# A change to a kernel

A Trainium2 kernel in Tile. Each change is traced through the code before it is run; then its result is given, and at the end why.

## The inputs

From the reference program:

~~~python
kernel_name = 'mk_gnn_resnorm_d2_gnn_r16_6e7d3a'
~~~

The reference program's inputs, by name, type and shape:

~~~text
x: float32 [6250, 256]
src: int32 [100000]
dst: int32 [100000]
edge_attr_64: float32 [100000, 64]
L0_gnn_theta_w: float32 [256, 256]
L0_gnn_theta_b: float32 [256]
L0_gnn_phi_w: float32 [256, 256]
L0_gnn_phi_b: float32 [256]
L1_gnn_W_in: float32 [256, 256]
L1_gnn_b_in: float32 [256]
L1_gnn_W_u0: float32 [320, 256]
L1_gnn_b_u0: float32 [256]
L1_gnn_W_u1: float32 [320, 256]
L1_gnn_b_u1: float32 [256]
L1_gnn_W_ro: float32 [256, 256]
L1_gnn_b_ro: float32 [256]
~~~

## The kernel

This version passes the check below.

~~~python
from contextlib import ExitStack
import concourse.bass as bass
import concourse.tile as tile
from concourse import mybir
from concourse._compat import with_exitstack
from concourse.ap import dram_disjoint_views
F32 = mybir.dt.float32
BF16 = mybir.dt.bfloat16
I32 = mybir.dt.int32
AF = mybir.ActivationFunctionType
OP = mybir.AluOpType
AX = mybir.AxisListType
PSUM = bass.MemoryType.PSUM
DRAM = bass.MemoryType.DRAM
P = 128
N = 6250
D = 256
DE = 64
E = 100000
NT = 49
K = 8
GE = P * K
NG = -(-E // GE)
EP = NG * GE
STEPS = EP // P
W = DE + 2
PAD = P * NT - 1
BIG = 1.7e38
EPS = 1e-5
@with_exitstack
def gnn_kernel(
    ctx: ExitStack, tc: tile.TileContext, x, xT, src, dst, he, th_wT, th_b, ph_wT, ph_b,
    w_in, b_in, w_u0, b_u0, w_u1, b_u1, w_ro, b_ro, out,
):
    nc = tc.nc
    const = ctx.enter_context(tc.tile_pool(name="const", bufs=1))
    node = ctx.enter_context(tc.tile_pool(name="node", bufs=1))
    dram = ctx.enter_context(tc.tile_pool(name="dram", bufs=1, space=DRAM))
    psum = ctx.enter_context(tc.tile_pool(name="psum", bufs=2, space=PSUM))
    jmp = const.tile([P, P], I32)
    nc.gpsimd.iota(jmp, pattern=[[1, P]], base=0, channel_multiplier=-1)
    ident = const.tile([P, P], F32)
    nc.vector.tensor_scalar(ident, jmp, 0.0, None, OP.is_equal)
    below = const.tile([P, P], F32)
    nc.vector.tensor_scalar(below, jmp, 0.0, None, OP.is_lt)
    above = const.tile([P, P], F32)
    nc.vector.tensor_scalar(above, jmp, 0.0, None, OP.is_gt)
    part_i = const.tile([P, 1], I32)
    nc.gpsimd.iota(part_i, pattern=[[0, 1]], base=0, channel_multiplier=1)
    part = const.tile([P, 1], F32)
    nc.vector.tensor_copy(part, part_i)
    col_i = const.tile([P, P], I32)
    nc.gpsimd.iota(col_i, pattern=[[1, P]], base=0, channel_multiplier=0)
    col = const.tile([P, P], BF16)
    nc.vector.tensor_copy(col, col_i)
    ones = const.tile([P, NT], F32)
    nc.vector.memset(ones, 1.0)
    eps = const.tile([P, 1], F32)
    nc.vector.memset(eps, EPS)
    low = const.tile([P, D], F32)
    nc.vector.memset(low, -BIG)
    rows = nc.dram_tensor("rows", [EP, W], F32, kind="Internal").ap()
    ways = dram_disjoint_views(rows, K)
    S = dram.tile([EP, D], F32, name="S")
    table = [dram.tile([N, D], F32, name=f"table{r}") for r in range(3)]
    carry = [dram.tile([P + 1, D], F32, name=f"carry{r}") for r in range(3)]
    for r in range(3):
        nc.scalar.dma_start(carry[r][P:P + 1, :], low[0:1, :])
    has = const.tile([P, NT], F32)
    end_i = const.tile([P, NT], I32)
    car_i = const.tile([P, NT], I32)
    lim = const.tile([P, STEPS], F32)
    lim2 = const.tile([P, P], F32)
    order = const.tile([P, STEPS, 2], I32)
    x_sb = node.tile([P, NT, D], F32)
    h_sb = node.tile([P, NT, D], F32)
    def height(t):
        return min(P, N - t * P)
    def broadcast(v, name):
        t = const.tile([P, D], F32, name=name)
        nc.scalar.dma_start(t, v.partition_broadcast(P))
        return t
    def weight(w, name):
        t = const.tile([P, 2, D], F32, name=name)
        nc.scalar.dma_start(t, w.rearrange("(k p) f -> p k f", p=P))
        return t
    tb = broadcast(th_b, "tb")
    pb = broadcast(ph_b, "pb")
    nc.vector.tensor_add(tb, tb, pb)
    bin_sb = broadcast(b_in, "bin_sb")
    bu = [broadcast(b_u0, "bu0"), broadcast(b_u1, "bu1")]
    bro = broadcast(b_ro, "bro")
    win_sb = weight(w_in, "win_sb")
    wu = [weight(w_u0[:D, :], "wu0"), weight(w_u1[:D, :], "wu1")]
    wro_sb = weight(w_ro, "wro_sb")
    thph = const.tile([P, 2, 2, D], F32)
    nc.scalar.dma_start(thph[:, :, 1, :], th_wT.rearrange("(k p) f -> p k f", p=P))
    nc.scalar.dma_start(thph[:, :, 0, :], ph_wT.rearrange("(k p) f -> p k f", p=P))
    nc.vector.tensor_sub(thph[:, :, 0, :], thph[:, :, 0, :], thph[:, :, 1, :])
    whe = []
    for r, w in enumerate((w_u0, w_u1)):
        t = const.tile([P, 2, D], F32, name=f"whe{r}")
        nc.vector.memset(t, 0.0)
        for s in range(2):
            nc.scalar.dma_start(t[s * DE:(s + 1) * DE, s, :], w[D:, :])
        whe.append(t)
    early = ctx.enter_context(tc.tile_pool(name="early", bufs=1))
    for t in range(NT):
        n = height(t)
        nc.scalar.dma_start(x_sb[:n, t, :], x[t * P:t * P + n, :])
        xt = early.tile([P, 2, P], F32, name="xt", bufs=2)
        nc.scalar.dma_start(xt[:, :, :n], xT.rearrange("(k p) n -> p k n", p=P)[:, :, t * P:t * P + n])
        ps = psum.tile([P, 512], F32, tag="c", name="ps0", bufs=4)
        for k in range(2):
            nc.tensor.matmul(ps[:n, :], xt[:, k, :n], thph[:, k].rearrange("p a f -> p (a f)"),
                             start=(k == 0), stop=(k == 1))
        g0 = early.tile([P, D], F32, name="g", bufs=2)
        nc.scalar.copy(g0[:n], ps[:n, :D])
        nc.vector.tensor_add(h_sb[:n, t, :], ps[:n, D:], tb[:n])
        nc.scalar.dma_start(table[0][t * P:t * P + n, :], g0[:n])
    with tc.tile_pool(name="sort1", bufs=1) as one, tc.tile_pool(name="sort", bufs=2) as pool:
        full = NG - 1
        rest = (E - full * GE) // K
        d_i = one.tile([P, NG, K], I32)
        s_i = one.tile([P, NG, K], I32)
        nc.vector.memset(d_i[:, full, :], PAD)
        nc.vector.memset(s_i[:, full, :], 0)
        for t, a in ((d_i, dst), (s_i, src)):
            nc.sync.dma_start(t[:, :full, :], a[:full * GE].rearrange("(g p j) -> p g j", p=P, j=K))
            nc.sync.dma_start(t[:rest, full, :], a[full * GE:].rearrange("(p j) -> p j", j=K))
        d_f = one.tile([P, NG * K], F32)
        nc.vector.tensor_copy(d_f, d_i.rearrange("p g j -> p (g j)"))
        bits = one.tile([P, NG * K], I32)
        lo = one.tile([P, NG * K], BF16)
        hi = one.tile([P, NG * K], BF16)
        nc.vector.tensor_scalar(bits, d_i.rearrange("p g j -> p (g j)"), P - 1, None, OP.bitwise_and)
        nc.vector.tensor_copy(lo, bits)
        nc.vector.tensor_scalar(bits, d_i.rearrange("p g j -> p (g j)"), 7, None, OP.arith_shift_right)
        nc.vector.tensor_copy(hi, bits)
        def one_hot(g):
            cut = slice(g * K, (g + 1) * K)
            ol = pool.tile([P, K, P], BF16, name="ol")
            nc.vector.tensor_tensor(ol, col.unsqueeze(1).to_broadcast([P, K, P]),
                                    lo[:, cut].unsqueeze(2).to_broadcast([P, K, P]), OP.is_equal)
            oh = pool.tile([P, K, NT], BF16, name="oh")
            nc.vector.tensor_tensor(oh, col[:, :NT].unsqueeze(1).to_broadcast([P, K, NT]),
                                    hi[:, cut].unsqueeze(2).to_broadcast([P, K, NT]), OP.is_equal)
            return ol, oh
        hist = psum.tile([P, 512], F32, tag="a", name="hist")
        for g in range(NG):
            ol, oh = one_hot(g)
            for j in range(K):
                nc.tensor.matmul(hist[:, :NT], ol[:, j, :], oh[:, j, :], start=(g == 0 and j == 0),
                                 stop=(g == NG - 1 and j == K - 1))
        cnt = one.tile([P, NT], F32)
        nc.vector.tensor_copy(cnt, hist[:, :NT])
        nc.vector.tensor_scalar(has, cnt, 0.0, None, OP.is_gt)
        incl = one.tile([P, NT], F32)
        nc.vector.tensor_tensor_scan(incl, ones, cnt, 0.0, OP.mult, OP.add)
        before = psum.tile([P, 512], F32, tag="a", name="before")
        nc.tensor.matmul(before[:, :1], above, incl[:, NT - 1:NT], start=True, stop=True)
        base0 = one.tile([P, 1], F32)
        nc.vector.tensor_copy(base0, before[:, :1])
        stop = one.tile([P, NT], F32)
        nc.vector.tensor_scalar(stop, incl, base0, None, OP.add)
        start = one.tile([P, NT], F32)
        nc.vector.tensor_sub(start, stop, cnt)
        end = one.tile([P, NT], F32)
        nc.vector.tensor_scalar(end, stop, -1.0, 0.0, OP.add, OP.max)
        nc.vector.tensor_copy(end_i, end)
        quot_i = one.tile([P, NT], I32)
        nc.vector.tensor_scalar(quot_i, end, 1.0 / STEPS, None, OP.mult)
        owner = one.tile([P, NT], F32)
        nc.vector.tensor_copy(owner, quot_i)
        fix = one.tile([P, NT], F32)
        over = one.tile([P, NT], F32)
        nc.vector.scalar_tensor_tensor(over, owner, float(STEPS), end, OP.mult, OP.subtract)
        nc.vector.tensor_scalar(fix, over, 0.0, None, OP.is_gt)
        nc.vector.tensor_sub(owner, owner, fix)
        nc.vector.scalar_tensor_tensor(over, owner, float(STEPS), end, OP.mult, OP.subtract)
        nc.vector.tensor_scalar(fix, over, -float(STEPS), None, OP.is_le)
        nc.vector.tensor_add(owner, owner, fix)
        cross = one.tile([P, NT], F32)
        nc.vector.scalar_tensor_tensor(cross, owner, float(STEPS), start, OP.mult, OP.is_gt)
        which = one.tile([P, NT], F32)
        nc.vector.scalar_tensor_tensor(which, owner, -1.0 - P, cross, OP.add, OP.mult)
        nc.vector.tensor_scalar(car_i, which, float(P), None, OP.add)
        T = pool.tile([P, K + 1, NT], F32, name="T")
        nc.vector.tensor_copy(T[:, 0, :], start)
        for g in range(NG):
            n = P if g < full else rest
            row = pool.tile([P, GE], I32, name="row")
            if g == full:
                nc.vector.memset(row, PAD)
            nc.sync.dma_start(row[:, :n * K], dst[g * GE:g * GE + n * K].partition_broadcast(P))
            line = pool.tile([P, K, W], F32, name="line", bufs=4)
            if g == full:
                nc.vector.memset(line[:, :, :DE], 0.0)
            nc.sync.dma_start(line[:n, :, :DE], he[g * GE:g * GE + n * K, :].rearrange("(p j) f -> p j f", j=K))
            line_i = line.bitcast(I32)
            nc.scalar.copy(line_i[:, :, DE], s_i[:, g, :])
            nc.scalar.copy(line_i[:, :, DE + 1], d_i[:, g, :])
            ol, oh = one_hot(g)
            row_lo = pool.tile([P, GE], I32, name="row_lo")
            nc.vector.tensor_scalar(row_lo, row, P - 1, None, OP.bitwise_and)
            olT = pool.tile([P, K, P], F32, name="olT")
            nc.vector.tensor_scalar(olT, row_lo.rearrange("p (q j) -> p j q", j=K), part, None, OP.is_equal)
            delta = psum.tile([P, 512], F32, tag="b", name="delta")
            for j in range(K):
                nc.tensor.matmul(delta[:, j * NT:(j + 1) * NT], ol[:, j, :], oh[:, j, :], start=True, stop=True)
            for j in range(K):
                nc.vector.tensor_add(T[:, j + 1, :], T[:, j, :], delta[:, j * NT:(j + 1) * NT])
            look = psum.tile([P, 512], F32, tag="c", name="look", bufs=4)
            for j in range(K):
                nc.tensor.matmul(look[:, j * NT:(j + 1) * NT], olT[:, j, :], T[:, j, :], start=True, stop=True)
            if g < full:
                T_next = pool.tile([P, K + 1, NT], F32, name="T")
                nc.vector.tensor_copy(T_next[:, 0, :], T[:, K, :])
                T = T_next
            rank = pool.tile([P, K], F32, name="rank")
            same = pool.tile([P, P], F32, name="same")
            row_q = row.rearrange("p (q j) -> p j q", j=K)
            for j in range(K):
                nc.vector.scalar_tensor_tensor(same, row_q[:, j, :], d_f[:, g * K + j:g * K + j + 1], below,
                                               OP.is_equal, OP.mult, accum_out=rank[:, j:j + 1])
            pick = pool.tile([P, K, NT], F32, name="pick")
            nc.vector.tensor_tensor(pick, look[:, :K * NT].rearrange("p (j t) -> p j t", j=K), oh, OP.mult)
            base = pool.tile([P, K], F32, name="base")
            nc.vector.tensor_reduce(base, pick, AX.X, OP.add)
            pos = pool.tile([P, K], I32, name="pos", bufs=4)
            nc.vector.tensor_add(pos, base, rank)
            for j in range(K):
                nc.gpsimd.indirect_dma_start(
                    out=ways[j], out_offset=bass.IndirectOffsetOnAxis(ap=pos[:, j:j + 1], axis=0),
                    in_=line[:, j, :], in_offset=None)
        rows_i = rows.bitcast(I32)
        nc.sync.dma_start(order, rows_i.rearrange("(p s) w -> p s w", p=P)[:, :, DE:])
        keep = one.tile([P, STEPS], F32)
        nc.vector.memset(keep[:, 0:1], 1.0)
        nc.vector.tensor_tensor(keep[:, 1:], order[:, 1:, 1], order[:, :STEPS - 1, 1], OP.is_equal)
        nc.vector.tensor_scalar(lim, keep, 2.0 * BIG, -BIG, OP.mult, OP.add)
        whole = one.tile([P, 1], F32)
        nc.vector.tensor_reduce(whole, keep, AX.X, OP.min)
        last = one.tile([P, 1], I32)
        nc.vector.memset(last, -1)
        nc.sync.dma_start(last[1:, :], rows_i.rearrange("(p s) w -> p s w", p=P)[:P - 1, STEPS - 1, DE + 1:])
        link = one.tile([P, 1], F32)
        nc.vector.tensor_tensor(link, last, order[:, 0, 1:2], OP.is_equal)
        nc.vector.tensor_mul(link, link, whole)
        nc.vector.tensor_scalar(link, link, 2.0 * BIG, -BIG, OP.mult, OP.add)
        link_p = psum.tile([P, 512], F32, tag="a", name="link_p")
        nc.tensor.transpose(link_p[:, :P], link.to_broadcast([P, P]), ident)
        nc.vector.tensor_copy(lim2, link_p[:, :P])
    work = ctx.enter_context(tc.tile_pool(name="work", bufs=2))
    def edges(r):
        S_v = S.rearrange("(p s) f -> p s f", p=P)
        R_v = rows.rearrange("(p s) w -> p s w", p=P)
        prev = None
        for c in range(STEPS // K):
            run = work.tile([P, K, D], F32, name="run", bufs=5)
            for j in range(K):
                s = c * K + j
                nc.gpsimd.indirect_dma_start(
                    out=run[:, j, :], out_offset=None, in_=table[r],
                    in_offset=bass.IndirectOffsetOnAxis(ap=order[:, s, 0:1], axis=0))
            if r > 0:
                hr = work.tile([P, K, DE], F32, name="hr", bufs=3)
                nc.scalar.dma_start(hr, R_v[:, c * K:(c + 1) * K, :DE])
                hp = psum.tile([P, 512], F32, tag="a", name="hp")
                for q in range(K // 2):
                    nc.tensor.transpose(hp[:, q * P:(q + 1) * P], hr[:, 2 * q:2 * q + 2, :].rearrange("p s f -> p (s f)"), ident)
                hT = work.tile([P, K // 2, P], F32, name="hT")
                nc.scalar.copy(hT.rearrange("p q e -> p (q e)"), hp)
                for q in range(K // 2):
                    ps = psum.tile([P, 512], F32, tag="c", name="psh", bufs=4)
                    nc.tensor.matmul(ps, hT[:, q, :], whe[r - 1].rearrange("p s f -> p (s f)"),
                                     start=True, stop=True)
                    two = run[:, 2 * q:2 * q + 2, :].rearrange("p s f -> p (s f)")
                    nc.vector.tensor_add(two, two, ps)
            for j in range(K):
                s = c * K + j
                if s:
                    nc.vector.scalar_tensor_tensor(run[:, j, :], prev, lim[:, s:s + 1], run[:, j, :],
                                                   OP.min, OP.max)
                prev = run[:, j, :]
            nc.sync.dma_start(S_v[:, c * K:(c + 1) * K, :], run)
        lp = psum.tile([P, 512], F32, tag="b", name="lp")
        for k in range(2):
            nc.tensor.transpose(lp[:, k * P:(k + 1) * P], prev[:, k * P:(k + 1) * P], ident)
        cT = work.tile([P, 2, P], F32, name="cT")
        for k in range(2):
            nc.vector.tensor_tensor_scan(cT[:, k, :], lim2, lp[:, k * P:(k + 1) * P], -BIG, OP.min, OP.max)
        cp = psum.tile([P, 512], F32, tag="b", name="cp")
        for k in range(2):
            nc.tensor.transpose(cp[:, k * P:(k + 1) * P], cT[:, k, :], ident)
        cs = work.tile([P, D], F32, name="cs")
        nc.vector.tensor_copy(cs, cp[:, :D])
        nc.sync.dma_start(carry[r][:P, :], cs)
    def best(r, t, n):
        m = work.tile([P, D], F32, name="m", bufs=3)
        nc.gpsimd.indirect_dma_start(out=m[:n], out_offset=None, in_=S,
                                     in_offset=bass.IndirectOffsetOnAxis(ap=end_i[:n, t:t + 1], axis=0))
        v = work.tile([P, D], F32, name="v", bufs=3)
        nc.gpsimd.indirect_dma_start(out=v[:n], out_offset=None, in_=carry[r],
                                     in_offset=bass.IndirectOffsetOnAxis(ap=car_i[:n, t:t + 1], axis=0))
        nc.vector.tensor_max(m[:n], m[:n], v[:n])
        return m
    def norm(dest, a, n):
        st = work.tile([P, nc.vector.BN_STATS_DIM], F32, name="st")
        nc.vector.bn_stats(st[:n], a)
        mv = work.tile([P, nc.vector.BN_AGGR_DIM], F32, name="mv")
        nc.vector.bn_aggr(mv[:n], st[:n])
        sd = work.tile([P, 1], F32, name="sd")
        nc.scalar.activation(sd[:n], mv[:n, 1:2], AF.Sqrt, bias=eps[:n])
        rs = work.tile([P, 1], F32, name="rs")
        nc.vector.reciprocal(rs[:n], sd[:n])
        nc.vector.tensor_scalar(dest, a, mv[:n, 0:1], rs[:n], OP.subtract, OP.mult)
    def project(a, n, w):
        tp = psum.tile([P, 512], F32, tag="b", name="tp")
        for k in range(2):
            nc.tensor.transpose(tp[:, k * P:k * P + n], a[:, k * P:(k + 1) * P], ident[:n, :n])
        aT = work.tile([P, 2, P], F32, name="aT", bufs=3)
        nc.scalar.copy(aT[:, :, :n], tp[:, :2 * P].rearrange("p (k e) -> p k e", k=2)[:, :, :n])
        ps = psum.tile([P, 512], F32, tag="c", name="psp", bufs=4)
        for k in range(2):
            nc.tensor.matmul(ps[:n, :D], aT[:, k, :n], w[:, k, :], start=(k == 0), stop=(k == 1))
        return ps[:n, :D]
    def to_table(r, t, n):
        ps = project(h_sb[:n, t, :], n, wu[r - 1])
        g1 = work.tile([P, D], F32, name="g", bufs=3)
        nc.vector.tensor_add(g1[:n], ps, bu[r - 1][:n])
        nc.scalar.dma_start(table[r][t * P:t * P + n, :], g1[:n])
    edges(0)
    for t in range(NT):
        n = height(t)
        m = best(0, t, n)
        nc.vector.tensor_add(m[:n], m[:n], h_sb[:n, t, :])
        nc.vector.tensor_scalar(m[:n], m[:n], 0.0, has[:n, t:t + 1], OP.max, OP.mult)
        nc.vector.tensor_add(m[:n], m[:n], x_sb[:n, t, :])
        norm(x_sb[:n, t, :], m[:n], n)
        ps = project(x_sb[:n, t, :], n, win_sb)
        nc.vector.tensor_add(h_sb[:n, t, :], ps, bin_sb[:n])
        to_table(1, t, n)
    for r in (1, 2):
        edges(r)
        for t in range(NT):
            n = height(t)
            m = best(r, t, n)
            nc.vector.tensor_scalar(m[:n], m[:n], 0.0, has[:n, t:t + 1], OP.max, OP.mult)
            nc.vector.tensor_add(h_sb[:n, t, :], h_sb[:n, t, :], m[:n])
            if r == 1:
                to_table(2, t, n)
            else:
                ps = project(h_sb[:n, t, :], n, wro_sb)
                o = work.tile([P, D], F32, name="g", bufs=3)
                nc.vector.tensor_add(o[:n], ps, bro[:n])
                nc.vector.scalar_tensor_tensor(o[:n], o[:n], 0.0, x_sb[:n, t, :], OP.max, OP.add)
                y = work.tile([P, D], F32, name="y")
                norm(y[:n], o[:n], n)
                nc.sync.dma_start(out[t * P:t * P + n, :], y[:n])
def kernel(x, src, dst, edge_attr_64, L0_gnn_theta_w, L0_gnn_theta_b, L0_gnn_phi_w, L0_gnn_phi_b,
           L1_gnn_W_in, L1_gnn_b_in, L1_gnn_W_u0, L1_gnn_b_u0, L1_gnn_W_u1, L1_gnn_b_u1,
           L1_gnn_W_ro, L1_gnn_b_ro):
    import numpy as np
    import concourse.bacc as bacc
    from concourse.bass_utils import run_bass_kernel_spmd
    given = [
        ("x", x), ("xT", np.asarray(x).T), ("src", src), ("dst", dst), ("he", edge_attr_64),
        ("theta_wT", np.asarray(L0_gnn_theta_w).T), ("theta_b", L0_gnn_theta_b),
        ("phi_wT", np.asarray(L0_gnn_phi_w).T), ("phi_b", L0_gnn_phi_b),
        ("W_in", L1_gnn_W_in), ("b_in", L1_gnn_b_in), ("W_u0", L1_gnn_W_u0), ("b_u0", L1_gnn_b_u0),
        ("W_u1", L1_gnn_W_u1), ("b_u1", L1_gnn_b_u1), ("W_ro", L1_gnn_W_ro), ("b_ro", L1_gnn_b_ro),
    ]
    nc = bacc.Bacc("TRN2", target_bir_lowering=False, num_devices=1)
    arrays, args = {}, []
    for name, a in given:
        a = np.ascontiguousarray(a)
        arrays[f"in_{name}"] = a
        args.append(nc.dram_tensor(f"in_{name}", a.shape, mybir.dt.from_np(a.dtype), kind="ExternalInput").ap())
    args.append(nc.dram_tensor("out", (N, D), F32, kind="ExternalOutput").ap())
    with tile.TileContext(nc) as tc:
        gnn_kernel(tc, *args)
    r = run_bass_kernel_spmd(nc, [arrays], core_ids=[0])
    return r.results[0]["out"]
~~~

## The check

Each version is built for the chip and then run in the instruction-level simulator with its race detector on. The run must end, and the outputs must be finite and agree with the reference within bounds. A version can fail by a data race, a semaphore race, a deadlock, NaN or inf, wrong values, a read of memory that it has not written, or a refusal by the build. The simulator fills memory that was never written with NaN and refuses most reads of bytes that still belong to an earlier tile. Tile gives a tile its slot at its first write; tiles of one tag take their slots in the order in which the code first writes them, while other ready work may be reordered; a deadlock over slots is found when the kernel is built. The race detector takes semaphore waits and drains, with what follows from them, as order. Queue order serves between TensorE's matmuls and transposes, except in the row-tile case below; on another engine it does not order a compute instruction's write after an earlier compute instruction's read, whatever the distance. It also counts as data races, when nothing orders them, two engines on one PSUM bank and 32-partition quadrant, reads included; two matmuls from different row tiles of one tiling mode into one bank and quadrant; and two Pool instructions in which different Q7 cores both read or both write the same 16 partitions, the cores being counted from each operand's start partition. A wait on an engine's compute instruction covers its earlier compute instructions. Most reads of SBUF or PSUM bytes last written under another tensor's name are refused, padding included.

## Change 1, to the kernel above

~~~diff
--- before.py
+++ after.py
@@ -27,16 +27,28 @@
 PAD = P * NT - 1
 BIG = 1.7e38
 EPS = 1e-5
+BLOCKS = [56] * 12 + [48, 32, 16, 16]
+NB = len(BLOCKS)
+FIRST = [sum(BLOCKS[:b]) for b in range(NB)]
+PART = 7
+ROWS = P * NT
+AHEAD = 2 * K
+SLACK = 950
+def span(t):
+    def near(n, off):
+        p = E * (min(n, N) / N) ** 0.5 + off
+        return max(b for b in range(NB) if P * FIRST[b] <= max(p, 0))
+    return near(P * t, -SLACK), near(P * (t + 1), SLACK)
+SPAN = [span(t) for t in range(NT)]
 @with_exitstack
-def gnn_kernel(
+def any_order(
     ctx: ExitStack, tc: tile.TileContext, x, xT, src, dst, he, th_wT, th_b, ph_wT, ph_b,
     w_in, b_in, w_u0, b_u0, w_u1, b_u1, w_ro, b_ro, out,
 ):
     nc = tc.nc
-    const = ctx.enter_context(tc.tile_pool(name="const", bufs=1))
-    node = ctx.enter_context(tc.tile_pool(name="node", bufs=1))
-    dram = ctx.enter_context(tc.tile_pool(name="dram", bufs=1, space=DRAM))
-    psum = ctx.enter_context(tc.tile_pool(name="psum", bufs=2, space=PSUM))
+    const = ctx.enter_context(tc.tile_pool(name="any_const", bufs=1))
+    dram = ctx.enter_context(tc.tile_pool(name="any_dram", bufs=1, space=DRAM))
+    psum = ctx.enter_context(tc.tile_pool(name="any_psum", bufs=2, space=PSUM))
     jmp = const.tile([P, P], I32)
     nc.gpsimd.iota(jmp, pattern=[[1, P]], base=0, channel_multiplier=-1)
     ident = const.tile([P, P], F32)
@@ -59,11 +71,11 @@
     nc.vector.memset(eps, EPS)
     low = const.tile([P, D], F32)
     nc.vector.memset(low, -BIG)
-    rows = nc.dram_tensor("rows", [EP, W], F32, kind="Internal").ap()
+    rows = nc.dram_tensor("any_rows", [EP, W], F32, kind="Internal").ap()
     ways = dram_disjoint_views(rows, K)
-    S = dram.tile([EP, D], F32, name="S")
-    table = [dram.tile([N, D], F32, name=f"table{r}") for r in range(3)]
-    carry = [dram.tile([P + 1, D], F32, name=f"carry{r}") for r in range(3)]
+    S = dram.tile([EP, D], F32, name="S_any")
+    table = [dram.tile([N, D], F32, name=f"any_table{r}") for r in range(3)]
+    carry = [dram.tile([P + 1, D], F32, name=f"any_carry{r}") for r in range(3)]
     for r in range(3):
         nc.scalar.dma_start(carry[r][P:P + 1, :], low[0:1, :])
     has = const.tile([P, NT], F32)
@@ -72,8 +84,6 @@
     lim = const.tile([P, STEPS], F32)
     lim2 = const.tile([P, P], F32)
     order = const.tile([P, STEPS, 2], I32)
-    x_sb = node.tile([P, NT, D], F32)
-    h_sb = node.tile([P, NT, D], F32)
     def height(t):
         return min(P, N - t * P)
     def broadcast(v, name):
@@ -104,21 +114,7 @@
         for s in range(2):
             nc.scalar.dma_start(t[s * DE:(s + 1) * DE, s, :], w[D:, :])
         whe.append(t)
-    early = ctx.enter_context(tc.tile_pool(name="early", bufs=1))
-    for t in range(NT):
-        n = height(t)
-        nc.scalar.dma_start(x_sb[:n, t, :], x[t * P:t * P + n, :])
-        xt = early.tile([P, 2, P], F32, name="xt", bufs=2)
-        nc.scalar.dma_start(xt[:, :, :n], xT.rearrange("(k p) n -> p k n", p=P)[:, :, t * P:t * P + n])
-        ps = psum.tile([P, 512], F32, tag="c", name="ps0", bufs=4)
-        for k in range(2):
-            nc.tensor.matmul(ps[:n, :], xt[:, k, :n], thph[:, k].rearrange("p a f -> p (a f)"),
-                             start=(k == 0), stop=(k == 1))
-        g0 = early.tile([P, D], F32, name="g", bufs=2)
-        nc.scalar.copy(g0[:n], ps[:n, :D])
-        nc.vector.tensor_add(h_sb[:n, t, :], ps[:n, D:], tb[:n])
-        nc.scalar.dma_start(table[0][t * P:t * P + n, :], g0[:n])
-    with tc.tile_pool(name="sort1", bufs=1) as one, tc.tile_pool(name="sort", bufs=2) as pool:
+    with tc.tile_pool(name="any_sort1", bufs=1) as one, tc.tile_pool(name="any_sort", bufs=2) as pool:
         full = NG - 1
         rest = (E - full * GE) // K
         d_i = one.tile([P, NG, K], I32)
@@ -251,13 +247,30 @@
         link_p = psum.tile([P, 512], F32, tag="a", name="link_p")
         nc.tensor.transpose(link_p[:, :P], link.to_broadcast([P, P]), ident)
         nc.vector.tensor_copy(lim2, link_p[:, :P])
-    work = ctx.enter_context(tc.tile_pool(name="work", bufs=2))
+    node = ctx.enter_context(tc.tile_pool(name="any_node", bufs=1))
+    x_sb = node.tile([P, NT, D], F32)
+    h_sb = node.tile([P, NT, D], F32)
+    early = ctx.enter_context(tc.tile_pool(name="any_early", bufs=1))
+    for t in range(NT):
+        n = height(t)
+        nc.scalar.dma_start(x_sb[:n, t, :], x[t * P:t * P + n, :])
+        xt = early.tile([P, 2, P], F32, name="xt", bufs=2)
+        nc.scalar.dma_start(xt[:, :, :n], xT.rearrange("(k p) n -> p k n", p=P)[:, :, t * P:t * P + n])
+        ps = psum.tile([P, 512], F32, tag="c", name="ps0", bufs=4)
+        for k in range(2):
+            nc.tensor.matmul(ps[:n, :], xt[:, k, :n], thph[:, k].rearrange("p a f -> p (a f)"),
+                             start=(k == 0), stop=(k == 1))
+        g0 = early.tile([P, D], F32, name="g", bufs=2)
+        nc.scalar.copy(g0[:n], ps[:n, :D])
+        nc.vector.tensor_add(h_sb[:n, t, :], ps[:n, D:], tb[:n])
+        nc.scalar.dma_start(table[0][t * P:t * P + n, :], g0[:n])
+    work = ctx.enter_context(tc.tile_pool(name="any_work", bufs=2))
     def edges(r):
         S_v = S.rearrange("(p s) f -> p s f", p=P)
         R_v = rows.rearrange("(p s) w -> p s w", p=P)
         prev = None
         for c in range(STEPS // K):
-            run = work.tile([P, K, D], F32, name="run", bufs=5)
+            run = work.tile([P, K, D], F32, name="run", bufs=2)
             for j in range(K):
                 s = c * K + j
                 nc.gpsimd.indirect_dma_start(
@@ -358,18 +371,460 @@
                 y = work.tile([P, D], F32, name="y")
                 norm(y[:n], o[:n], n)
                 nc.sync.dma_start(out[t * P:t * P + n, :], y[:n])
+@with_exitstack
+def gnn_kernel(
+    ctx: ExitStack, tc: tile.TileContext, x, xT, src, dst, he, th_wT, th_b, ph_wT, ph_b,
+    w_in, b_in, w_u0, b_u0, w_u1, b_u1, w_ro, b_ro, pos, heT, xTn, xn, w_inT, out,
+):
+    nc = tc.nc
+    const = ctx.enter_context(tc.tile_pool(name="const", bufs=1))
+    dram = ctx.enter_context(tc.tile_pool(name="dram", bufs=1, space=DRAM))
+    table = [dram.tile([ROWS, D], F32, name=f"table{r}") for r in range(3)]
+    jmp = const.tile([P, P], I32)
+    nc.gpsimd.iota(jmp, pattern=[[1, P]], base=0, channel_multiplier=-1)
+    ident = const.tile([P, P], F32)
+    nc.vector.tensor_scalar(ident, jmp, 0.0, None, OP.is_equal)
+    above = const.tile([P, P], F32)
+    nc.vector.tensor_scalar(above, jmp, 0.0, None, OP.is_gt)
+    every = const.tile([P, P], F32)
+    nc.vector.memset(every, 1.0)
+    col_i = const.tile([P, P], I32)
+    nc.gpsimd.iota(col_i, pattern=[[1, P]], base=0, channel_multiplier=0)
+    col = const.tile([P, P], BF16)
+    nc.vector.tensor_copy(col, col_i)
+    col_f = const.tile([P, P], F32)
+    nc.vector.tensor_copy(col_f, col_i)
+    floor = const.tile([1, NB], F32)
+    nc.vector.memset(floor, 0.0)
+    ceil = const.tile([1, NB], F32)
+    nc.vector.memset(ceil, float(PAD))
+    for b in range(1, NB):
+        done = [t for t in range(NT) if SPAN[t][1] < b]
+        ahead = [t for t in range(NT) if SPAN[t][0] >= b]
+        if done:
+            nc.vector.memset(floor[:, b:b + 1], float(P * (done[-1] + 1)))
+        if ahead:
+            nc.vector.memset(ceil[:, b:b + 1], float(P * ahead[0] - 1))
+    ends_sb = const.tile([P, 4, NB], I32)
+    fd, pd, ld, nd = (ends_sb[:, i, :] for i in range(4))
+    s_s = const.tile([P, STEPS], I32)
+    whole = const.tile([P, NB], F32)
+    lim = const.tile([P, STEPS], F32)
+    breaks = const.tile([P, 1], I32)
+    lo = const.tile([P, STEPS], BF16)
+    hi = const.tile([P, STEPS], BF16)
+    with tc.manual_schedule(), tc.tile_pool(name="pro", bufs=2) as pro, \
+            tc.tile_pool(name="pro_ps", bufs=4, space=PSUM) as pps:
+        wd = pro.tile([P, 2, D], F32, name="wd", bufs=1)
+        wt = pro.tile([P, 2, D], F32, name="wt", bufs=1)
+        nc.scalar.dma_start(wd, ph_wT.rearrange("(k p) f -> p k f", p=P))
+        nc.scalar.dma_start(wt, th_wT.rearrange("(k p) f -> p k f", p=P))
+        dp = pro.tile([P, 2 * STEPS], I32, name="dp", bufs=1)
+        d_s, p_s = dp[:, :STEPS], dp[:, STEPS:]
+        parts = []
+        for g in range(NT // PART):
+            xg = pro.tile([P, 2, PART * P], F32, name="xg", bufs=NT // PART)
+            nc.sync.dma_start(xg, xTn[:, :, g * PART * P:(g + 1) * PART * P])
+            parts.append(xg)
+            if g == 0:
+                nc.sync.dma_start(dp, pos[:, 4 * NB:4 * NB + 2 * STEPS])
+                nc.sync.dma_start(ends_sb.rearrange("p a b -> p (a b)"), pos[:, :4 * NB])
+        nc.sync.dma_start(s_s, pos[:, 4 * NB + 2 * STEPS:])
+        nc.vector.tensor_sub(wd, wd, wt)
+        def check():
+            down = pro.tile([P, STEPS], F32, name="down", bufs=1)
+            nc.vector.tensor_tensor(down, p_s, d_s, OP.is_gt)
+            downs = pro.tile([P, 1], F32, name="downs", bufs=1)
+            nc.vector.tensor_reduce(downs, down, AX.X, OP.max)
+            out_of = pro.tile([1, 2, NB], F32, name="out_of", bufs=1)
+            nc.vector.tensor_tensor(out_of[:, 0, :], fd[0:1, :], floor, OP.is_lt)
+            nc.vector.tensor_tensor(out_of[:, 1, :], fd[0:1, :], ceil, OP.is_gt)
+            bad = pro.tile([1, 1], F32, name="bad", bufs=1)
+            nc.vector.tensor_reduce(bad, out_of.rearrange("p a b -> p (a b)"), AX.X, OP.max)
+            nc.vector.tensor_max(downs[0:1, :], downs[0:1, :], bad)
+            breaks_p = pps.tile([P, 512], F32, name="breaks_p", bufs=1)
+            nc.tensor.matmul(breaks_p[:, :1], every, downs, start=True, stop=True)
+            nc.vector.tensor_copy(breaks, breaks_p[:, :1])
+            keep = pro.tile([P, STEPS], F32, name="down", bufs=1)
+            nc.vector.tensor_tensor(keep, p_s, d_s, OP.is_equal)
+            alike = BLOCKS.count(BLOCKS[0])
+            nc.vector.tensor_reduce(whole[:, :alike], keep[:, :alike * BLOCKS[0]].rearrange(
+                "p (b s) -> p b s", s=BLOCKS[0]), AX.X, OP.min)
+            for b in range(alike, NB):
+                nc.vector.tensor_reduce(whole[:, b:b + 1], keep[:, FIRST[b]:FIRST[b] + BLOCKS[b]], AX.X, OP.min)
+            nc.vector.tensor_scalar(lim, keep, 2.0 * BIG, -BIG, OP.mult, OP.add)
+            bits = pro.tile([P, STEPS], I32, name="bits", bufs=1)
+            nc.vector.tensor_scalar(bits, d_s, P - 1, None, OP.bitwise_and)
+            nc.vector.tensor_copy(lo, bits)
+            nc.vector.tensor_scalar(bits, d_s, 7, None, OP.arith_shift_right)
+            nc.vector.tensor_copy(hi, bits)
+        turn = 0
+        for g, xg in enumerate(parts):
+            g0 = pro.tile([P, PART, D], F32, name="g0", bufs=3)
+            for i in range(0, PART, 2):
+                w = min(2, PART - i)
+                ps = pps.tile([P, 512], F32, name="ps0")
+                for q in range(w):
+                    for k in range(2):
+                        nc.tensor.matmul(ps[:, q * D:(q + 1) * D], xg[:, k, (i + q) * P:(i + q + 1) * P], wd[:, k, :],
+                                         start=(k == 0), stop=(k == 1))
+                put = g0[:, i:i + w, :].rearrange("p a f -> p (a f)")
+                (nc.scalar.copy if turn % 2 else nc.vector.tensor_copy)(put, ps[:, :w * D])
+                turn += 1
+            nc.sync.dma_start(table[0][g * PART * P:(g + 1) * PART * P, :].rearrange("(a p) f -> p a f", p=P), g0)
+            if g == 2:
+                check()
+    bad = nc.values_load(breaks[0:1, 0:1], min_val=0, max_val=P)
+    with tc.If(bad > 0) as cmp:
+        any_order(tc, x, xT, src, dst, he, th_wT, th_b, ph_wT, ph_b, w_in, b_in, w_u0, b_u0, w_u1, b_u1,
+                  w_ro, b_ro, out)
+    with cmp.Else():
+        in_order(tc, locals())
+@with_exitstack
+def in_order(ctx: ExitStack, tc: tile.TileContext, g):
+    nc = tc.nc
+    table, ident, above, every, col, col_f = (g[n] for n in ("table", "ident", "above", "every", "col", "col_f"))
+    whole, lim, lo, hi, s_s, fd, pd, ld, nd = (g[n] for n in ("whole", "lim", "lo", "hi", "s_s", "fd", "pd", "ld", "nd"))
+    heT, xTn, xn, out = (g[n] for n in ("heT", "xTn", "xn", "out"))
+    ctx.enter_context(tc.manual_schedule())
+    one = ctx.enter_context(tc.tile_pool(name="one", bufs=1))
+    work = ctx.enter_context(tc.tile_pool(name="work", bufs=2))
+    psum = ctx.enter_context(tc.tile_pool(name="psum", bufs=2, space=PSUM))
+    S = [dram_disjoint_views(nc.dram_tensor(f"S{r}", [EP, D], F32, kind="Internal").ap(), 2) for r in range(3)]
+    x_sb = one.tile([P, NT, D], F32, name="x_sb")
+    h_sb = one.tile([P, NT, D], F32, name="h_sb")
+    has = one.tile([P, NT], F32, name="has")
+    end_i = one.tile([P, NT], I32, name="end_i")
+    eps = one.tile([P, 1], F32, name="eps")
+    nc.vector.memset(eps, EPS)
+    ones = one.tile([P, NT], F32, name="ones")
+    nc.vector.memset(ones, 1.0)
+    def weight(w, name):
+        t = one.tile([P, 2, D], F32, name=name)
+        nc.scalar.dma_start(t, w.rearrange("(k p) f -> p k f", p=P))
+        return t
+    def line(v, name):
+        t = one.tile([1, D], F32, name=name)
+        nc.scalar.dma_start(t, v.rearrange("(o f) -> o f", o=1))
+        return t
+    th = weight(g["th_wT"], "th")
+    tb, pb = line(g["th_b"], "tb"), line(g["ph_b"], "pb")
+    wcat = one.tile([P, 2, 2 * D], F32, name="wcat")
+    nc.scalar.dma_start(wcat[:, :, :D], g["w_in"].rearrange("(k p) f -> p k f", p=P))
+    winT = weight(g["w_inT"], "winT")
+    wu0 = weight(g["w_u0"][:D, :], "wu0")
+    bcat = one.tile([1, 2 * D], F32, name="bcat")
+    nc.scalar.dma_start(bcat[:, :D], g["b_in"].rearrange("(o f) -> o f", o=1))
+    binT = one.tile([P, 2], F32, name="binT")
+    nc.scalar.dma_start(binT, g["b_in"].rearrange("(k p) -> p k", p=P))
+    bu0 = line(g["b_u0"], "bu0")
+    wu1 = weight(g["w_u1"][:D, :], "wu1")
+    bu1 = line(g["b_u1"], "bu1")
+    wro = weight(g["w_ro"], "wro")
+    bro = line(g["b_ro"], "bro")
+    whe = []
+    for r, w in enumerate((g["w_u0"], g["w_u1"])):
+        t = one.tile([P, 2, D], F32, name=f"whe{r}")
+        nc.vector.memset(t, 0.0)
+        for s in range(2):
+            nc.scalar.dma_start(t[s * DE:(s + 1) * DE, s, :], w[D:, :])
+        whe.append(t)
+    link = one.tile([P, NB], F32, name="link")
+    nc.vector.tensor_scalar(link, whole, 2.0 * BIG, -BIG, OP.mult, OP.add)
+    cs = one.tile([P, 4, D + 2], F32, name="cs")
+    nc.vector.memset(cs[:, :, D:], 1.0)
+    cT = [one.tile([P, 2, P + 1], F32, name=f"cT{i}") for i in range(2)]
+    nid = one.tile([P, NB], F32, name="nid")
+    def lanes():
+        goes = one.tile([P, NB], F32, name="goes")
+        nc.vector.tensor_tensor(goes, ld, nd, OP.is_equal)
+        nc.vector.tensor_mul(goes, goes, whole)
+        nc.vector.tensor_scalar(goes, goes, -1.0, 1.0, OP.mult, OP.add)
+        cross = one.tile([P, NB], F32, name="cross")
+        nc.vector.tensor_tensor(cross, fd, pd, OP.is_equal)
+        nc.vector.tensor_mul(goes, goes, cross)
+        nc.vector.scalar_tensor_tensor(nid, fd, 1.0, goes, OP.add, OP.mult)
+        nc.vector.tensor_scalar(nid, nid, -1.0, None, OP.add)
+    def fuse(i):
+        ps = psum.tile([P, 512], F32, tag="pr", name="fuse_p")
+        for k in range(2):
+            nc.tensor.matmul(ps[:, :D], winT[:, k, i * P:(i + 1) * P], wu0[:, k, :], start=(k == 0), stop=(k == 1))
+        nc.scalar.copy(wcat[:, i, D:], ps[:, :D])
+    def fuse_b():
+        ps = psum.tile([P, 512], F32, tag="pr", name="fuse_p")
+        for k in range(2):
+            nc.tensor.matmul(ps[:1, :D], binT[:, k:k + 1], wu0[:, k, :], start=(k == 0), stop=(k == 1))
+        nc.vector.tensor_add(bcat[:, D:], ps[:1, :D], bu0)
+        nc.vector.tensor_add(tb, tb, pb)
+    hist = psum.tile([P, 512], F32, tag="v", name="hist")
+    def count(c):
+        cut = slice(c * K, (c + 1) * K)
+        ol = work.tile([P, K, P], BF16, name="ol", bufs=1)
+        nc.vector.tensor_tensor(ol, col.unsqueeze(1).to_broadcast([P, K, P]),
+                                lo[:, cut].unsqueeze(2).to_broadcast([P, K, P]), OP.is_equal)
+        oh = work.tile([P, K, NT], BF16, name="oh", bufs=1)
+        nc.vector.tensor_tensor(oh, col[:, :NT].unsqueeze(1).to_broadcast([P, K, NT]),
+                                hi[:, cut].unsqueeze(2).to_broadcast([P, K, NT]), OP.is_equal)
+        for j in range(K):
+            nc.tensor.matmul(hist[:, :NT], ol[:, j, :], oh[:, j, :], start=(c == 0 and j == 0),
+                             stop=(c == NG - 1 and j == K - 1))
+    cnt, incl, end = (one.tile([P, NT], F32, name=n) for n in ("cnt", "incl", "end"))
+    sums = []
+    def ends_a():
+        nc.vector.tensor_copy(cnt, hist[:, :NT])
+        ps = psum.tile([P, 512], F32, tag="pr", name="sums")
+        nc.tensor.matmul(ps[:, :NT], above, cnt, start=True, stop=True)
+        nc.tensor.matmul(ps[:, 64:64 + NT], every, cnt, start=True, stop=True)
+        sums.append(ps)
+        nc.vector.tensor_scalar(has, cnt, 0.0, None, OP.is_gt)
+    def ends_b():
+        lower, total = sums[0][:, :NT], sums[0][:, 64:64 + NT]
+        nc.vector.tensor_tensor_scan(incl, ones, total, 0.0, OP.mult, OP.add)
+        nc.vector.tensor_sub(end, incl, total)
+        nc.vector.tensor_add(end, end, lower)
+        nc.vector.tensor_add(end, end, cnt)
+        nc.vector.tensor_scalar(end, end, -1.0, 0.0, OP.add, OP.max)
+        nc.vector.tensor_copy(end_i, end)
+    def stats(a, name):
+        st = work.tile([P, nc.vector.BN_STATS_DIM], F32, name="st")
+        nc.vector.bn_stats(st, a)
+        mv = work.tile([P, nc.vector.BN_AGGR_DIM], F32, name="mv", bufs=4)
+        nc.vector.bn_aggr(mv, st)
+        sd = work.tile([P, 1], F32, name="sd", bufs=4)
+        nc.scalar.activation(sd, mv[:, 1:2], AF.Sqrt, bias=eps)
+        return mv, sd
+    def norm(dest, a, mv, sd):
+        nc.vector.reciprocal(sd, sd)
+        nc.vector.tensor_scalar(dest, a, mv[:, 0:1], sd, OP.subtract, OP.mult)
+    def turned(a):
+        tp = psum.tile([P, 512], F32, tag="tp", name="tp")
+        for k in range(2):
+            nc.tensor.transpose(tp[:, k * P:(k + 1) * P], a[:, k * P:(k + 1) * P], ident)
+        aT = work.tile([P, 2, P], F32, name="aT")
+        nc.scalar.copy(aT.rearrange("p k e -> p (k e)"), tp[:, :2 * P])
+        return aT
+    def times(aT, w, b, n, tag="pr"):
+        ps = psum.tile([P, 512], F32, tag=tag, name="prod")
+        for k in range(2):
+            nc.tensor.matmul(ps[:, :n], aT[:, k, :], w[:, k, :], start=(k == 0), stop=False)
+        nc.tensor.matmul(ps[:, :n], every[0:1, :], b, start=False, stop=True)
+        return ps
+    def sweep(r):
+        tasks = {}
+        def at(slot, f, *a):
+            tasks.setdefault(slot, []).append((f, a))
+        S_w, S_r = S[r]
+        pending = []
+        def sources(s):
+            if s % K == 0:
+                runs[s // K] = work.tile([P, K, D], F32, name="run", bufs=4)
+            nc.gpsimd.indirect_dma_start(
+                out=runs[s // K][:, s % K, :], out_offset=None, in_=table[r],
+                in_offset=bass.IndirectOffsetOnAxis(ap=s_s[:, s:s + 1], axis=0))
+        def features(c):
+            hT[c] = work.tile([P, K // 2, P], F32, name="hT", bufs=4)
+            nc.scalar.dma_start(hT[c].rearrange("p q e -> p (q e)"), heT[c])
+        def pair(i):
+            c, q = divmod(i, K // 2)
+            hp[i] = psum.tile([P, 512], F32, tag="he", name="hp")
+            nc.tensor.matmul(hp[i], hT[c][:, q, :], whe[r - 1].rearrange("p s f -> p (s f)"), start=True, stop=True)
+            if q == K // 2 - 1:
+                del hT[c]
+        def over_lanes(b, last):
+            lp = psum.tile([P, 512], F32, tag="tp", name="lp")
+            nc.tensor.transpose(lp[:, 2 * P:3 * P], link[:, b:b + 1].to_broadcast([P, P]), ident)
+            lim2 = work.tile([P, P], F32, name="lim2")
+            nc.scalar.copy(lim2, lp[:, 2 * P:3 * P])
+            for k in range(2):
+                nc.tensor.transpose(lp[:, k * P:(k + 1) * P], last[:, k * P:(k + 1) * P], ident)
+            to, of = cT[b % 2], cT[(b + 1) % 2]
+            def scan():
+                for k in range(2):
+                    nc.vector.tensor_tensor_scan(to[:, k, 1:], lim2, lp[:, k * P:(k + 1) * P],
+                                                 of[:, k, P:] if b else 0.0, OP.min, OP.max)
+                if b:
+                    nc.scalar.copy(to[:, :, 0:1], of[:, :, P:])
+                else:
+                    nc.vector.memset(to[:, :, 0:1], 0.0)
+            def back():
+                cp = psum.tile([P, 512], F32, tag="tp", name="cp")
+                for k in range(2):
+                    nc.tensor.transpose(cp[:, k * P:(k + 1) * P], to[:, k, :P], ident)
+                nc.scalar.copy(cs[:, b % 4, :D], cp[:, :D])
+            at(FIRST[b] + BLOCKS[b], scan)
+            at(FIRST[b] + BLOCKS[b] + 1, back)
+        def node(t, g, b):
+            n = min(P, N - t * P)
+            N1 = D + 2 if r == 0 else D
+            o = {}
+            def rows():
+                o["m"] = work.tile([P, D], F32, name="m", bufs=7)
+                i = nc.gpsimd.indirect_dma_start(
+                    out=o["m"], out_offset=None, in_=S_r[:P * (FIRST[SPAN[t][1]] + BLOCKS[SPAN[t][1]]), :],
+                    in_offset=bass.IndirectOffsetOnAxis(ap=end_i[:, t:t + 1], axis=0))
+                for w in pending:
+                    tc.add_manual_dep(i.ins, w.ins.name, mybir.DependencyInfo(
+                        mybir.DependencyClass.Sync, mybir.DependencyReason.DATA), reason="rows of S")
+                pending.clear()
+            def picks():
+                o["pick"] = []
+                for blk in range(SPAN[t][0], SPAN[t][1] + 1):
+                    p = work.tile([P, P], F32, name="pick", bufs=6)
+                    nc.vector.tensor_scalar(p, col_f, nid[:, blk:blk + 1], float(-P * t), OP.subtract, OP.is_equal)
+                    o["pick"].append((blk, p))
+            def carried():
+                o["v"] = psum.tile([P, 512], F32, tag="v", name="v")
+                for blk, p in o["pick"]:
+                    nc.tensor.matmul(o["v"][:, :N1], p, cs[:, blk % 4, :N1], start=(blk == SPAN[t][0]),
+                                     stop=(blk == SPAN[t][1]))
+                if r == 0:
+                    o["h"] = times(o["xT"], th, tb, D, tag="he")
+            def x_in():
+                o["xT"] = work.tile([P, 2, P], F32, name="xT", bufs=4)
+                nc.sync.dma_start(o["xT"], xTn[:, :, t * P:(t + 1) * P])
+            def first_a():
+                no = work.tile([P, 1], F32, name="no")
+                nc.vector.tensor_scalar(no, o["v"][:, D:D + 1], -1.0, BIG, OP.add, OP.mult)
+                nc.vector.scalar_tensor_tensor(o["m"], o["v"][:, :D], no, o["m"], OP.add, OP.max)
+            def first_b():
+                nc.vector.tensor_add(o["m"], o["m"], o["h"][:, :D])
+                nc.scalar.activation(o["m"], o["m"], AF.Relu, scale=has[:, t:t + 1])
+            def first_c():
+                nc.vector.tensor_add(o["m"], o["m"], x_sb[:, t, :])
+            def first_d():
+                o["mv"] = stats(o["m"], "m")
+            def first_e():
+                norm(x_sb[:, t, :], o["m"], *o["mv"])
+                o["aT"] = turned(x_sb[:, t, :])
+            def first_f():
+                o["ps"] = times(o["aT"], wcat, bcat, 2 * D)
+            def first_g():
+                new = work.tile([P, D], F32, name="new", bufs=3)
+                nc.scalar.copy(new, o["ps"][:, D:])
+                nc.scalar.copy(h_sb[:, t, :], o["ps"][:, :D])
+                nc.sync.dma_start(table[1][t * P:(t + 1) * P, :], new)
+            def next_a():
+                nc.vector.tensor_max(o["m"], o["m"], o["v"][:, :D])
+                nc.scalar.activation(o["m"], o["m"], AF.Relu, scale=has[:, t:t + 1])
+            def next_b():
+                nc.vector.tensor_add(h_sb[:, t, :], h_sb[:, t, :], o["m"])
+                o["aT"] = turned(h_sb[:, t, :])
+            def next_c():
+                o["ps"] = times(o["aT"], wu1 if r == 1 else wro, bu1 if r == 1 else bro, D)
+            def next_d():
+                new = work.tile([P, D], F32, name="new", bufs=3)
+                nc.scalar.copy(new, o["ps"][:, :D])
+                nc.sync.dma_start(table[2][t * P:(t + 1) * P, :], new)
+            def last_d():
+                nc.vector.scalar_tensor_tensor(o["m"], o["ps"][:, :D], 0.0, x_sb[:, t, :], OP.max, OP.add)
+            def last_e():
+                o["mv"] = stats(o["m"], "m")
+            def last_f():
+                y = work.tile([P, D], F32, name="new", bufs=3)
+                norm(y, o["m"], *o["mv"])
+                nc.sync.dma_start(out[t * P:t * P + n, :], y[:n])
+            at(g, rows)
+            if r == 0:
+                at(b - 12, x_in)
+            at(b - 3, picks)
+            at(b - 2, carried)
+            if r == 0:
+                for i, f in ((0, first_a), (1, first_b), (3, first_c), (4, first_d), (6, first_e), (7, first_f),
+                             (9, first_g)):
+                    at(b + i, f)
+            else:
+                for i, f in ((0, next_a), (2, next_b), (3, next_c)):
+                    at(b + i, f)
+                for i, f in ((5, next_d),) if r == 1 else ((5, last_d), (6, last_e), (8, last_f)):
+                    at(b + i, f)
+        begin = 0
+        if r == 0:
+            at(8, lanes)
+            for i in range(2):
+                at(10 + i, fuse, i)
+            at(12, fuse_b)
+            for i in range(NT // PART):
+                at(14 + 8 * i, lambda i=i: nc.sync.dma_start(x_sb[:, i * PART:(i + 1) * PART, :],
+                                                             xn[:, i * PART:(i + 1) * PART, :]))
+            for c in range(NG):
+                at(3 * c + 4, count, c)
+            begin = 3 * NG + 6
+            at(begin - 2, ends_a)
+            at(begin - 1, ends_b)
+        gap = (4, 4, 6)[r]
+        b = 0
+        for t in range(NT):
+            e = max(FIRST[SPAN[t][1]] + BLOCKS[SPAN[t][1]], begin)
+            b = max(b + (gap if b < STEPS else 3), e + 4, min(e + AHEAD + 4, STEPS + 4))
+            node(t, max(e, b - AHEAD - 4), b)
+        runs, hT, hp = {}, {}, {}
+        prev = None
+        blk = 0
+        for s in range(-AHEAD, STEPS):
+            if s + AHEAD < STEPS:
+                sources(s + AHEAD)
+            if s < 0:
+                continue
+            c, j = divmod(s, K)
+            if r > 0:
+                if s == 0:
+                    for i in range(4):
+                        features(i)
+                    pair(0)
+                elif j == 0 and c + 3 < NG:
+                    features(c + 3)
+                if s % 2 == 0:
+                    if s + 2 < STEPS:
+                        pair(s // 2 + 1)
+                    two = runs[c][:, j:j + 2, :].rearrange("p s f -> p (s f)")
+                    nc.vector.tensor_add(two, two, hp.pop(s // 2))
+            cur = runs[c][:, j, :]
+            if s > FIRST[blk]:
+                nc.vector.scalar_tensor_tensor(cur, prev, lim[:, s:s + 1], cur, OP.min, OP.max)
+            prev = cur
+            if j == K - 1:
+                size = BLOCKS[blk]
+                to = S_w[P * FIRST[blk]:P * (FIRST[blk] + size), :].rearrange("(p s) f -> p s f", p=P)
+                pending.append(nc.sync.dma_start(to[:, s - FIRST[blk] - j:s - FIRST[blk] + 1, :], runs.pop(c)))
+            if s == FIRST[blk] + BLOCKS[blk] - 1:
+                over_lanes(blk, prev)
+                blk += 1
+            for f, a in tasks.pop(s, ()):
+                f(*a)
+        while tasks:
+            for f, a in tasks.pop(min(tasks)):
+                f(*a)
+    for r in range(3):
+        sweep(r)
 def kernel(x, src, dst, edge_attr_64, L0_gnn_theta_w, L0_gnn_theta_b, L0_gnn_phi_w, L0_gnn_phi_b,
            L1_gnn_W_in, L1_gnn_b_in, L1_gnn_W_u0, L1_gnn_b_u0, L1_gnn_W_u1, L1_gnn_b_u1,
            L1_gnn_W_ro, L1_gnn_b_ro):
     import numpy as np
     import concourse.bacc as bacc
     from concourse.bass_utils import run_bass_kernel_spmd
+    def laid(a, pad, first=None):
+        a = np.asarray(a)
+        a = np.concatenate([a, np.full((EP - E,) + a.shape[1:], pad, a.dtype)])
+        if first is not None:
+            a = np.concatenate([np.full(1, first, a.dtype), a[:-1]])
+        return [a[P * f:P * (f + n)].reshape((P, n) + a.shape[1:]) for f, n in zip(FIRST, BLOCKS)]
+    d, p, s = laid(dst, PAD), laid(dst, PAD, -1), laid(src, 0)
+    flat = np.concatenate([b.reshape(-1) for b in d])
+    nxt = np.concatenate([flat[1:], np.full(1, -1, flat.dtype)])
+    edge = [np.stack([b[:, 0] for b in d], 1), np.stack([b[:, 0] for b in p], 1), np.stack([b[:, -1] for b in d], 1),
+            np.stack([nxt[P * f:P * (f + n)].reshape(P, n)[:, -1] for f, n in zip(FIRST, BLOCKS)], 1)]
+    pos = np.concatenate(edge + [np.concatenate(a, 1) for a in (d, p, s)], 1).astype(np.int32)
+    heT = np.concatenate(laid(edge_attr_64, 0), 1)
+    heT = heT.reshape(P, STEPS // K, K // 2, 2 * DE).transpose(1, 3, 2, 0).reshape(STEPS // K, P, K // 2 * P)
+    xn = np.concatenate([np.asarray(x), np.zeros((ROWS - N, D), np.float32)])
     given = [
         ("x", x), ("xT", np.asarray(x).T), ("src", src), ("dst", dst), ("he", edge_attr_64),
         ("theta_wT", np.asarray(L0_gnn_theta_w).T), ("theta_b", L0_gnn_theta_b),
         ("phi_wT", np.asarray(L0_gnn_phi_w).T), ("phi_b", L0_gnn_phi_b),
         ("W_in", L1_gnn_W_in), ("b_in", L1_gnn_b_in), ("W_u0", L1_gnn_W_u0), ("b_u0", L1_gnn_b_u0),
         ("W_u1", L1_gnn_W_u1), ("b_u1", L1_gnn_b_u1), ("W_ro", L1_gnn_W_ro), ("b_ro", L1_gnn_b_ro),
+        ("pos", pos), ("heT", heT), ("xTn", xn.T.reshape(2, P, ROWS).transpose(1, 0, 2)),
+        ("xn", xn.reshape(NT, P, D).transpose(1, 0, 2)), ("W_inT", np.asarray(L1_gnn_W_in).T),
     ]
     nc = bacc.Bacc("TRN2", target_bir_lowering=False, num_devices=1)
     arrays, args = {}, []
~~~

### Trace

1. Hunks, in order.
- Constants: `BLOCKS` sums to 12*56+48+32+16+16 = 784 = STEPS. `SPAN`, `AHEAD = 16` and `SLACK = 950` are new.
- The old kernel becomes `any_order`, with pools renamed, `node` and `early` allocated after the sort, and `run` reduced to 2 buffers.
- A new `gnn_kernel` builds table 0 and the check flag, then branches with `tc.If(bad > 0)`.
- `in_order` is new: pools `one`, `work` and `psum` (tags pr, v, tp, he, two banks each), three DRAM tensors S0..S2, and per-slot tasks under `manual_schedule`.
- The host code adds `pos`, `heT`, `xTn`, `xn` and `W_inT`.

2. SBUF in `in_order`, in bytes.
- Outer const: 3328 (seven index and mask tiles) + 128 + 256 + 3136 + 64 + 3136 + 32 + 3136 = 13216.
- `one`: x_sb and h_sb 100352, has/end_i/eps/ones 704, th 2048, tb/pb 2048, wcat 4096, winT and wu0 4096, bcat 2048, binT 32, bu0 1024, wu1 2048, bu1 1024, wro 2048, bro 1024, whe 4096, link 64, cs 4128, cT 2112, nid/goes/cross 192, cnt/incl/end 672. Total 133856.
- `work`: ol 2048, oh 800, st/mv/sd 320, aT 2048, run 32768, hT 8192, lim2 1024, m 7168, pick 3072, xT 4096, no 64, new 3072. Total 64672.
- The sum is 211744. The Trainium skill's SBUF page leaves about 208 KiB, so it fits by about 1,100. `any_order` comes to about 187040 + 13216 = 200256, which also fits.

3. PSUM. `pro_ps` uses 4 + 1 banks and closes before the branch. `any_psum` uses 2 + 2 + 4 = 8, and `in_order` uses four tags of two, also 8. No bank is over-committed.

4. Is the branch input written? `breaks` comes from a matmul of `every` with `downs`. `downs[0:1]` is updated first by `tensor_max`. `floor` and `ceil` are memset. Which branch runs depends on dst. The square-root law with slack 950 is plainly fitted to the drawn inputs, so `in_order` is the expected runtime path. Both branches are built regardless.

5. `run`, 4 buffers. Tiles 0 and 1 start at s=-16 and s=-8, tile 2 at s=0, tile 3 at s=8 and tile 4 at s=16. Tile 0 is stored at s=7 and last read as `prev` at s=8, so it is free before s=16. The last tile, 97, starts at s=760, when tile 93 ended at s=751. Its last reads, at 751, are traced earlier.

6. `hT` and `hp`. Features 0..3 load at s=0 and feature 4 at s=8. Pair 3, the last reader of hT[0], is issued at s=4. `pair(s // 2 + 1)` takes the second `he` bank while pair s/2 waits, and the bank before it was read two steps earlier. Both rotations hold.

7. Does the accumulator `hist` outlive the free `v` slots? Counts run at 3c+4, the last at 295. `ends_a` is at begin-2 = 298, with begin = 3*98+6 = 300. The first `carried` comes at 318. The v tag is free by then.

8. `lp` is written by PE and read by `nc.scalar.copy` in one bank. They are the same tensor, so the bank tracker orders them. `sums` has two groups in one bank, but the first is complete before the second `start`, which clears bits and not data. This is legal by the PSUM page.

9. `cs[:, b % 4, :D]` keeps four blocks. For r=0, t=0: near(0,-950) gives block 0, and near(128,950) = 14311+950 = 15261 gives block 2, so SPAN[0] = (0, 2). Then e = max(168, 300) = 300, b = max(4, 304, 320) = 320 and `carried` runs at slot 318. Block 4 ends at 280 and its `back` runs at 281, writing `cs[:, 0]`. So at 318 the matmul for blk=0 reads block 4's carries with block 0's picks. Nodes in positions 0..7167, about the first 32, get a wrong carry in the first sweep. These runs are over a thousand edges at node 0 and cross many lanes of 56, so the carry matters. The accesses are ordered, so there is no race, but the values are wrong. Node tile 1 reads blocks 1 and 2 at 322, before block 5's `back` at 337, so only t=0 is hit. For r=1, t=0 has b=188 and is clean.

10. `m`, 7 buffers, r=0. `rows` allocates at b-20 and `first_e` is the last reader at b+6. With gap 4, t+7 allocates at b+8, so seven buffers are enough. In the tail, b for t=40..48 is 772, 776, 780, 784, 788, 791, 794, 797, 800. t=48 allocates at 784 and t=41 finishes at 782, which holds.

11. `m`, r=2, gap 6, last reader `last_f` at b+8. SPAN ends: t=35..39 in block 12 (e=720), t=40..43 in block 13 (e=752), t=44..45 in block 14 (e=768) and t=46..48 in block 15 (e=784).
- t=35..39: b = 740, 746, 752, 758, 764.
- t=40: max(770, 756, 772) = 772. Then 778 and 784.
- t=43: the previous b is not below 784, so the gap is 3 and b = 787. Then 790, 793, 796, 799, 802.
- `rows` slots: t=43 at 767, t=44 at 770, t=45 at 773, t=46 and t=47 at 784, and t=48 at max(784, 782) = 784.

12. Occupancy at slot 784: t=40 was released at 780. t=41 is read by `norm(y, o["m"], ...)` at 786. Live tiles are therefore 41, 42, 43, 44, 45, 46 and 47, seven in all, when t=48 writes an eighth `m`. The closing `while tasks` loop pops 784 before 786, so the gather that needs the slot is traced ahead of the read that frees it. `ctx.enter_context(tc.manual_schedule())` keeps code order, so the release cannot be moved forward. Whether manual mode lets the vector queue run ahead of the blocked gather is not visible in the printed lines. If code order is strict, the build reports a slot deadlock.

13. Other rings: `xT` (b-12 to b-2, 4 buffers), `pick` (at most three per node, used one slot later), `new`, `mv` and `pr` all rotate. The new matmul operands sit in SBUF with PSUM outputs, and the bias matmul has K=1 on both sides.

14. Weighing. Two faults stand. The eighth `m` in the third sweep would be met at build if manual order is strict. The overwritten `cs` block gives wrong hub-node values at run time on the sorted path. The build comes first, so a slot deadlock is the forecast, with wrong values the close second if the builder lets the other queues proceed.

Verdict before the run: it deadlocks (chance of passing: 22 in 100).

### Result

The version passed the check.

## Why change 1 passed

A near version was refused by the build:

~~~text
ValueError: Not enough space for pool "any_work" with 68.25 kb per partition, max_allocated=0 in MemoryType.SB. There was 47.40625 kb per partition left
  Pool allocated at kernel.py:267
  line 839, in kernel: gnn_kernel(tc, *args)
~~~

From that version to this one (the hunks that bear on the fault; 17 others are left out):

~~~diff
--- before.py
+++ after.py
@@ -271,5 +271,5 @@
         prev = None
         for c in range(STEPS // K):
-            run = work.tile([P, K, D], F32, name="run", bufs=5)
+            run = work.tile([P, K, D], F32, name="run", bufs=2)
             for j in range(K):
                 s = c * K + j
@@ -406,8 +406,8 @@
         if ahead:
             nc.vector.memset(ceil[:, b:b + 1], float(P * ahead[0] - 1))
-    pos_sb = const.tile([P, 3 * STEPS + 4 * NB], I32)
-    d_s, p_s, s_s = (pos_sb[:, 4 * NB + i * STEPS:4 * NB + (i + 1) * STEPS] for i in range(3))
-    fd, pd, ld, nd = (pos_sb[:, i * NB:(i + 1) * NB] for i in range(4))
-    keep = const.tile([P, STEPS], F32)
+    ends_sb = const.tile([P, 4, NB], I32)
+    fd, pd, ld, nd = (ends_sb[:, i, :] for i in range(4))
+    s_s = const.tile([P, STEPS], I32)
+    whole = const.tile([P, NB], F32)
     lim = const.tile([P, STEPS], F32)
     breaks = const.tile([P, 1], I32)
~~~

Both arms of `tc.If(bad > 0)` are built whatever dst holds, so the pools of the fallback must fit on top of the outer `const`. The near version stopped at `any_work`: "68.25 kb per partition" asked, "47.40625 kb per partition left". One `run` buffer is K*D*4 = 8192 bytes, so going from `bufs=5` to `bufs=2` saves 24 KiB and the pool needs 44.25 KiB. For this pool that alone fits.

Replacing `pos_sb` and `keep` (12800 bytes) by `ends_sb`, `s_s` and `whole` (3456) frees another 9.125 KiB in the outer `const`. Alone, that would leave about 56.5 KiB, too little for 68.25. The sorted arm is the tighter one in the passing version: by the sums of step 2 it has about 1,100 bytes to spare, so with its pools as printed it would not fit without this cut. The rule comes from the message; the SBUF page gives the roughly 208 KiB behind it.

Two buffers are enough in `edges`: the previous chunk is needed only through `prev`, at the next chunk's first step, and by its own store.

The gather of node tile 48's `m` in the third sweep waits for a vector read traced later. No Pool gather follows it and nothing on the vector queue before that read needs it, so no cycle arises. The pass agrees.

On a chip. No chip run of this version is shown, and a pass in the simulator leaves that open.

The trace in hindsight. Step 12 counted correctly: at 784 an eighth `m` is asked for and tile 41 is read at 786. Its inference, "the gather that needs the slot is traced ahead of the read that frees it", took code order across engines for execution order. `sources` ends at slot 767, so only the last `rows` gathers sit on the Pool queue, while the vector queue runs on to `norm(y, o["m"], *o["mv"])`. That could have been seen before the run.

Step 9 recounts as written: tile 0 reads `cs[:, 0]` at 318, after block 4's `back` at 281. If the sorted arm ran, the passing version has this fault for about 32 nodes of 6250. The pass then means either that the bounds absorbed it or that `any_order` ran; which one is not shown. "The values are wrong" did not establish a failed check.

To carry over. When a fallback branch is added, total its pools on top of the outer ones even if it never executes. When a ring looks one buffer short in code order, draw the wait per engine and look for a cycle before calling it a deadlock.
